# A change to a kernel

A Trainium2 kernel in Tile for eight cores. Each change is traced through the code before it is run; then its result is given, and at the end why.

## The inputs

From the reference program:

~~~python
kernel_name = 'mk_seq_preln_d1_jaxref_r8_396c38'
~~~

The reference program's inputs, by name, type and shape, before any split over the cores:

~~~text
L0_attn_hidden_states: bfloat16 [8, 256, 128]
L0_attn_gate_w: bfloat16 [128, 8]
L0_attn_ln_w: bfloat16 [8, 128]
L0_attn_w_up: bfloat16 [8, 128, 512]
L0_attn_conv_w: bfloat16 [8, 256, 4]
L0_attn_conv_b: bfloat16 [8, 256]
L0_attn_q_w: bfloat16 [8, 64, 4, 4]
L0_attn_k_w: bfloat16 [8, 64, 4, 4]
L0_attn_v_w: bfloat16 [8, 64, 4, 4]
L0_attn_ig_w: bfloat16 [8, 768, 4]
L0_attn_ig_b: bfloat16 [8, 4]
L0_attn_fg_w: bfloat16 [8, 768, 4]
L0_attn_fg_b: bfloat16 [8, 4]
L0_attn_on_w: bfloat16 [8, 256]
L0_attn_skip_w: bfloat16 [8, 256]
L0_attn_w_down: bfloat16 [8, 256, 128]
L0_ffn_router_w: bfloat16 [8, 128]
L0_ffn_w_gate: bfloat16 [8, 128, 256]
L0_ffn_w_up: bfloat16 [8, 128, 256]
L0_ffn_w_down: bfloat16 [8, 256, 128]
~~~

## The kernel

This version passes the check below.

~~~python
import numpy as np
import ml_dtypes
from concourse import mybir
DT = mybir.dt
BF = DT.bfloat16
F16 = DT.float16
F32 = DT.float32
AF = mybir.ActivationFunctionType
OP = mybir.AluOpType
AX = mybir.AxisListType
ET = mybir.EngineType
C, CF = 96, 112
LNEXP, SILU = "natural_log_exp_and_others", "silu_and_others"
PIECES = 4
def input_shard_spec():
    cores = ("core_a", "core_b", "hbm")
    own = {"q_w": 4, "k_w": 4, "v_w": 4, "ig_w": 3, "skip_w": 2, "on_w": 2, "w_down": 3}
    spec = {f"L0_attn_{k}": (cores,) + (None,) * (n - 1) for k, n in own.items()}
    spec["L0_attn_hidden_states"] = (cores, None, None)
    return spec
def _consts():
    p = np.arange(128)
    ident = np.eye(128)
    tri = (p[:, None] <= p[None, :]).astype(float)
    iota2 = np.broadcast_to(np.repeat(np.arange(1, 129), 2)[None, :], (128, 256)).astype(float)
    mask4 = (p[:, None] // 4 == p[None, :] // 4).astype(float)
    cent = np.eye(128) - (p[:, None] // 64 == p[None, :] // 64) / 64.0
    allc = np.concatenate([ident, tri, iota2, mask4, cent], 1)
    n = np.arange(32)
    rep = (n[:, None] == p[None, :] // 4).astype(float)
    reps = np.concatenate([rep] + [rep * (p[None, :] % 4 == b) for b in range(4)], 1)
    bf = ml_dtypes.bfloat16
    return allc.astype(bf), reps.astype(bf)
def kernel(tc, ins, outs):
    nc = tc.nc
    pe, act, dve, gp = nc.tensor, nc.scalar, nc.vector, nc.gpsimd
    g = {k[3:]: v for k, v in ins.items()}
    x_in = g["attn_hidden_states"]
    out = outs[0]
    allc, reps = _consts()
    c_dram = nc.inline_tensor(allc, name="c_all")
    r_dram = nc.inline_tensor(reps, name="c_rep")
    def bc(ap, shape):
        return ap.to_broadcast(shape)
    with tc.sbuf_pool(name="w", bufs=1) as wp, \
            tc.psum_pool(name="ps", bufs=1) as pp, tc.psum_pool(name="pacc", bufs=1) as pa, \
            nc.allow_non_contiguous_dma(reason="layouts"), \
            nc.allow_low_precision(reason="16-bit operands"), \
            tc.manual_schedule():
        def W(name, shape, dt=BF):
            return wp.tile(shape, dt, name=name, tag=name)
        turn = [0]
        def PS(dt=F32, n=512, b=None):
            if b is None:
                b = turn[0] % 6
                turn[0] += 1
            return pp.tile([128, n], dt, name=f"ps{b}", tag=f"ps{b}")
        def load(name, shape, src, eng=None, dst=None):
            t = W(name, shape)
            (eng or nc.sync).dma_start(out=t[:] if dst is None else dst(t), in_=src)
            return t
        act.preload_act_table_set(LNEXP)
        x = load("x", [128, 2, 128], x_in[0].rearrange("(p t) d -> p t d", t=2))
        cst = load("cst", [128, 256], c_dram[:, 0:256])
        gate = load("gate", [128, 8], g["attn_gate_w"][:, :])
        rp = load("rp", [32, 640], r_dram[:, :])
        nat = W("nat", [32, 6, 16])
        for i, nm in ((2, "v"), (1, "k"), (0, "q")):
            nc.sync.dma_start(out=nat[:, 2 * i:2 * i + 2], in_=g[f"attn_{nm}_w"].rearrange("e (f n) o b -> n (e f) (o b)", f=2))
        wup = W("wup", [128, 8, 512])
        wup_src = g["attn_w_up"].rearrange("e d c -> d e c")
        def load_up(i, eng):
            eng.dma_start(out=wup[:, 2 * i:2 * i + 2, :], in_=wup_src[:, 2 * i:2 * i + 2, :])
        cst2 = load("cst2", [128, 512], c_dram[:, 256:768])
        nig = load("nig", [32, 6, 16], g["attn_ig_w"].rearrange("e (c n o) h -> n (e c) (o h)", c=6, o=4))
        load_up(0, nc.sync)
        load_up(1, nc.sync)
        load_up(2, nc.sync)
        load_up(3, nc.sync)
        sko = W("sko", [128, 2, 2])
        nc.sync.dma_start(out=sko[:, 0, :], in_=g["attn_skip_w"].rearrange("e (f p) -> p (e f)", f=2))
        nc.sync.dma_start(out=sko[:, 1, :], in_=g["attn_on_w"].rearrange("e (f p) -> p (e f)", f=2))
        wdn = load("wdn", [128, 2, 128], g["attn_w_down"].rearrange("e (f p) d -> p (e f) d", f=2))
        cw_n = W("cw_n", [16, 512])
        ln_n = W("ln_n", [8, 128])
        cb_n = W("cb_n", [16, 128])
        gp.dma_start(out=ln_n[:], in_=g["attn_ln_w"][:, :])
        gp.dma_start(out=cw_n[:], in_=g["attn_conv_w"].rearrange("e (f p) k -> (e f) (p k)", f=2))
        gp.dma_start(out=cb_n[:], in_=g["attn_conv_b"].rearrange("e (f p) -> (e f) p", f=2))
        igb_n = load("igb_n", [32, 1], g["attn_ig_b"].rearrange("e (h o) -> (e h) o", o=1))
        rw_n = load("rw_n", [8, 128], g["ffn_router_w"][:, :])
        ident, tri = cst[:, 0:128], cst[:, 128:256]
        iota2, mask4, cent = cst2[:, 0:256], cst2[:, 256:384], cst2[:, 384:512]
        ones = W("ones", [128, 512])
        dve.memset(ones[:], 1.0)
        lns = W("lns", [128, 3], F32)
        SQE = float(np.sqrt(2e-5))
        dve.memset(lns[:, 0:1], float(-28.0 * np.log(2.0)))
        dve.memset(lns[:, 1:2], 1e-6 * SQE)
        dve.memset(lns[:, 2:3], 1e-5)
        zl = W("zl", [128, 128])
        gp.memset(zl[:], 0.0)
        fbank = [pa.tile([128, 512], F32, name="fill", tag="fill")]
        def fill(n, cols=512):
            fillb = fbank[0]
            for _ in range(n):
                pe.matmul(fillb[:, 0:cols], lhsT=ones[:, 0:128], rhs=ones[:, 0:cols], start=True, stop=True)
        fill(5)
        def ln_stats(src, tag):
            st = W("st" + tag, [128, 2, 6], F32)
            mv = W("mv" + tag, [128, 2, 2], F32)
            for t in range(2):
                dve.bn_stats(st[:, t, :], src[:, t, :])
            for t in range(2):
                dve.bn_aggr(mv[:, t, :], st[:, t, :])
            return mv
        def route(lps, tag):
            l3 = lps[:, 0:16].rearrange("p (t e) -> p t e", t=2)
            mx = W("mx" + tag, [128, 2, 8], F32)
            mk = W("mk" + tag, [128, 2, 8])
            for t in range(2):
                dve.max(mx[:, t, :], lps[:, 8 * t:8 * t + 8])
            dve.tensor_tensor(mk[:], l3, bc(mx[:, :, 1:2], [128, 2, 8]), OP.is_ge)
            cps = PS()
            pe.matmul(cps[:, 0:8], lhsT=tri, rhs=mk[:, 0, :], start=True, stop=True)
            pe.matmul(cps[:, 8:16], lhsT=tri, rhs=mk[:, 1, :], start=True, stop=False)
            pe.matmul(cps[:, 8:16], lhsT=ones[:, 0:128], rhs=mk[:, 0, :], start=False, stop=True)
            return l3, mx, mk, W("pm" + tag, [128, 2, 8]), cps
        def slot_of(pm, cps, mk):
            dve.tensor_tensor(pm[:].rearrange("p t e -> p (t e)"), cps[:, 0:16], mk[:].rearrange("p t e -> p (t e)"), OP.mult)
        def count_over(cps, cap, tag):
            m = W("cm" + tag, [128, 8], F32)
            dve.max(m[:], cps)
            return m
        def onehot(P, pm, q, cap):
            dve.tensor_tensor(P[:, q],
                              bc(iota2[:, 0:2 * cap].rearrange("p (c e) -> p c e", e=2).unsqueeze(1), [128, 2, cap, 2]),
                              bc(pm[:, :, 2 * q:2 * q + 2].unsqueeze(2), [128, 2, cap, 2]), OP.is_equal)
        def gather(P, xn_, q, cap, b=None):
            gps = PS(b=b)
            for t in range(2):
                pe.matmul(gps[:, 0:2 * cap], lhsT=xn_[:, t, :], rhs=P[:, q, t].rearrange("p c e -> p (c e)"),
                          start=(t == 0), stop=(t == 1))
            return gps[:, 0:2 * cap].rearrange("p (c e) -> p e c", e=2)
        def weigh_p(Pw, P, w_, cap, q, eng):
            for t in range(2):
                eng.tensor_tensor(Pw[:, q, t], P[:, q, t], bc(w_[:, t, 2 * q:2 * q + 2].unsqueeze(1), [128, cap, 2]), OP.mult)
        def make_pt(Pw, PT, cap, q, on_act=True, b=None):
            tp = PS(BF, 1024, b)
            for e in range(2):
                for t in range(2):
                    i = 2 * e + t
                    pe.transpose(tp[0:cap, 128 * i:128 * i + 128], Pw[:, q, t, :, e], ident)
            (act.copy if on_act else dve.tensor_copy)(PT[0:cap, 2 * q:2 * q + 2].rearrange("p e t k -> p (e t k)"), tp[0:cap, 0:512])
        fresh = set()
        def add_mm(bank, o, lhsT, rhs):
            pe.matmul(o, lhsT=lhsT, rhs=rhs, start=bank in fresh, stop=True, skip_group_check=True)
            fresh.discard(bank)
        def scatter_begin():
            ops = pa.tile([128, 512], F32, name="acc", tag="acc")
            fresh.add("acc")
            return ops
        def scatter(ops, PT, y, cap, q):
            for t in range(2):
                for e in (2 * q, 2 * q + 1):
                    add_mm("acc", ops[:, 128 * t:128 * t + 128], PT[0:cap, e, t, :], y[0:cap, e, :])
        natv = nat[:].rearrange("n s (o b) -> n s o b", o=4)
        par = W("par", [128, 40], F32)
        lnw, cw, cb = par[:, 0:8], par[:, 8:24], par[:, 24:40]
        T = W("T", [128, 6, 4])
        Rv = W("Rv", [128, 2, 4])
        m4 = bc(mask4.rearrange("p (n b) -> p n b", b=4).unsqueeze(1), [128, 2, 32, 4])
        BDV = W("BDV", [128, 2, 128])
        my_m = W("my_m", [128, 256], F16)
        my_v = W("my_v", [128, 272])
        my_l = W("my_l", [128, 512])
        own_ps = pa.tile([128, 512], F32, name="acc", tag="acc")
        par_ps = PS(BF, 1024, 4)
        Tq, Rv_, Kx = own_ps[:, 0:24], own_ps[:, 32:40], own_ps[:, 64:96]
        def own_pe1():
            pe.transpose(par_ps[:, 0:8], ln_n[:], ident[0:8, 0:8])
            pe.transpose(par_ps[:, 8:24], cw_n[:].rearrange("q (p k) -> q p k", k=4)[:, :, 3], ident[0:16, 0:16])
            pe.transpose(par_ps[:, 24:40], cb_n[:], ident[0:16, 0:16])
            for o in range(4):
                pe.matmul(Rv_, lhsT=rp[:, 128 + 128 * o:256 + 128 * o], rhs=natv[:, 4:6, o, :], start=(o == 0), stop=(o == 3))
            pe.matmul(Kx, lhsT=rp[:, 0:128], rhs=nat[:, 2:4].rearrange("n s x -> n (s x)"), start=True, stop=True)
            for b in range(4):
                pe.matmul(Tq, lhsT=rp[:, 128 + 128 * b:256 + 128 * b], rhs=natv[:, :, :, b], start=(b == 0), stop=(b == 3))
        def own_dve1():
            dve.tensor_copy(T[:].rearrange("p s o -> p (s o)"), Tq)
            dve.tensor_copy(Rv[:].rearrange("p s b -> p (s b)"), Rv_)
            dve.tensor_tensor(prod[:], bc(T[:, 0:2, :].unsqueeze(2), [128, 2, 4, 4]), Kx.rearrange("p (s o b) -> p s b o", s=2, o=4), OP.mult)
        prod = W("prod", [128, 2, 4, 4], F32)
        Mb = W("Mb", [128, 2, 4], F16)
        def own_dve2():
            dve.tensor_reduce(Mb[:], prod[:], AX.X, OP.add)
            gp.tensor_tensor(my_m[:].rearrange("p (s n b) -> p s n b", s=2, b=4), bc(Mb[:].unsqueeze(2), [128, 2, 32, 4]), m4, OP.mult)
        def own_dve3():
            gp.tensor_tensor(BDV[:].rearrange("p s (n b) -> p s n b", b=4), bc(Rv[:].unsqueeze(2), [128, 2, 32, 4]), m4, OP.mult)
        def own_pe2():
            for f in range(2):
                pe.matmul(own_ps[:, 256 + 128 * f:384 + 128 * f], lhsT=BDV[:, f, :], rhs=cent, start=True, stop=True)
            pe.matmul(own_ps[:, 128:224], lhsT=rp[:, 0:128], rhs=nig[:].rearrange("n c x -> n (c x)"), start=True, stop=True)
        pg = W("pg", [128, 6, 4, 4], F32)
        gr = W("gr", [128, 6, 4], F32)
        def own_dve4():
            dve.tensor_tensor(pg[:], bc(T[:].unsqueeze(2), [128, 6, 4, 4]), own_ps[:, 128:224].rearrange("p (c o h) -> p c h o", c=6, o=4), OP.mult)
        def own_dve5():
            dve.tensor_reduce(gr[:], pg[:], AX.X, OP.add)
        def own_dve7():
            gp.tensor_tensor(my_v[:, 256:264].rearrange("p (f h) -> p f h", f=2), gr[:, 0:2], gr[:, 2:4], OP.add)
            gp.tensor_copy(my_v[:, 264:272].rearrange("p (f h) -> p f h", f=2), gr[:, 4:6])
        def own_dve6():
            for i in range(2):
                gp.tensor_tensor(my_l[:, 256 * i:256 * i + 256].rearrange("p (f d) -> p f d", f=2), wdn[:],
                                 bc(sko[:, i, :].unsqueeze(2), [128, 2, 128]), OP.mult)
        M = W("M", [128, 8, 256], F16)
        VC = W("VC", [128, 8, 272])
        L = W("L", [128, 8, 512])
        fg = W("fg", [128, 8, 256])
        fu = W("fu", [128, 8, 256])
        fd = W("fd", [128, 8, 2, 128])
        def load_late():
            for t in (fg[0:1, 0, 0:1], fu[0:1, 0, 0:1], fd[0:1, 0, 0, 0:1]):
                gp.memset(t, 0.0)
            nc.sync.dma_start(out=fg[:], in_=g["ffn_w_gate"].rearrange("e d c -> d e c"))
            nc.sync.dma_start(out=fu[:], in_=g["ffn_w_up"].rearrange("e d c -> d e c"))
            nc.sync.dma_start(out=fd[:].rearrange("p e f d -> p e (f d)"), in_=g["ffn_w_down"].rearrange("e (p f) d -> p e (f d)", f=2))
        pl = W("pl", [128, 8], F32)
        we = W("we", [128, 2, 8])
        th = W("th", [128, 2, 8], F32)
        we_steps = [
            lambda: act.activation(th[:], dl[:], AF.Tanh),
            lambda: dve.tensor_scalar(th[:], th[:], 0.5, 0.5, OP.mult, OP.add),
            lambda: dve.tensor_tensor(we[:], th[:], mk[:], OP.mult)]
        igb = W("igb", [32, 96])
        rwc = W("rwc", [128, 8], F32)
        identf = W("identf", [128, 128], F32)
        def prep1(t):
            add_mm("accv", t[:, 64:72], rw_n[:], ident[0:8, 0:8])
            for i in range(2):
                add_mm("accv", t[:, 80:88], ones[:, 0:128], mk[:, i, :])
            return t
        mv = ln_stats(x, "a")
        vv = W("vv", [128, 2, 2], F32)
        dve.tensor_scalar(vv[:, 0, :], mv[:, :, 1], 1e-5, None, OP.add)
        dve.tensor_scalar(vv[:, 1, :], mv[:, :, 1], 1.0 + 1e-5, 1e-10, OP.mult, OP.add)
        rr = W("rr", [128, 2, 2], F32)
        act.activation(rr[:], vv[:], AF.Ln)
        act.activation(rr[:], rr[:], AF.Exp, scale=-0.5)
        hm = W("hm", [128, 2])
        gp.memset(hm[:], 0.0)
        gp.memset(hm[0:64, 0:1], 8.0)
        gp.memset(hm[64:128, 1:2], 8.0)
        gp.memset(igb[:], 0.0)
        onesf = W("onesf", [128, 128], F32)
        gp.memset(onesf[:], 1.0)
        xt_ps = PS(BF, 1024)
        for t in range(2):
            pe.transpose(xt_ps[:, 128 * t:128 * t + 128], x[:, t, :], ident)
        gs_ps = PS()
        pe.matmul(gs_ps[:, 0:8], lhsT=ones[:, 0:128], rhs=gate[:], start=True, stop=True)
        fill(7, 128)
        xT = W("xT", [128, 256])
        act.copy(xT[:], xt_ps[:, 0:256])
        gc = W("gc", [128, 8], F32)
        ghl = W("ghl", [128, 2, 8])
        dve.scalar_tensor_tensor(gc[:], gs_ps[:, 0:8], -1.0 / 128.0, gate[:], OP.mult, OP.add)
        dve.scalar_tensor_tensor(ghl[:, 0, :], gs_ps[:, 0:8], -1.0 / 128.0, gate[:], OP.mult, OP.add)
        dve.tensor_tensor(ghl[:, 1, :], gc[:], ghl[:, 0, :], OP.subtract)
        nmr = W("nmr", [128, 2], F32)
        dve.scalar_tensor_tensor(nmr[:], mv[:, :, 0], -1.0, rr[:, 1, :], OP.mult, OP.mult)
        lps = PS()
        for t in range(2):
            for i in range(2):
                pe.matmul(lps[:, 8 * t:8 * t + 8], lhsT=xT[:, 128 * t:128 * t + 128], rhs=ghl[:, i, :], start=(i == 0), stop=(i == 1))
        own_pe1()
        fill(2, 128)
        xn = W("xn", [128, 2, 128], F16)
        for t in range(2):
            act.activation(xn[:, t, :], x[:, t, :], AF.Identity, bias=nmr[:, t:t + 1], scale=rr[:, 1, t:t + 1])
        act.copy(par[:], par_ps[:, 0:40])
        act.preload_act_table_set(SILU)
        l3, mx, mk, pm, cps = route(lps, "a")
        fill(4, 128)
        dl = W("dl", [128, 2, 8], F32)
        hs = W("hs", [128, 2, 1], F32)
        dve.tensor_tensor(hs[:], mx[:, :, 0:1], mx[:, :, 1:2], OP.add)
        own_dve1()
        slot_of(pm, cps, mk)
        dve.scalar_tensor_tensor(dl[:], bc(hs[:], [128, 2, 8]), -0.5, l3, OP.mult, OP.add)
        P = W("Pa", [128, 4, 2, C, 2])
        Pw = W("Pwa", [128, 4, 2, C, 2])
        onehot(P, pm, 0, C)
        dve.tensor_tensor(dl[:], dl[:], bc(rr[:, 0, :].unsqueeze(2), [128, 2, 8]), OP.mult)
        def v4(ps, cap=C):
            return ps[:, 0:4 * cap].rearrange("p (s c) -> p s c", s=4)
        def attn(pm, first, hooks):
            xg = W("xga", [128, 8, C], F16)
            PT = W("PTa", [128, 8, 2, 128])
            accs = []
            sz, Bt, At, vz, sq = (W(n, [128, 16, C]) for n in ("sz", "Bt", "At", "vz", "sq"))
            xm, ca, pr = (W(n, [128, 16, C], F16) for n in ("xm", "ca", "pr"))
            mps, zps, h = {}, {}, hooks
            gvs = {}
            def gatm(q):
                gvs[q] = gather(P, xn, q, C, (5, 0, 5, 0)[q])
            def gat(q):
                dve.tensor_tensor(xg[:, 2 * q:2 * q + 2, :], gvs[q], bc(lnw[:, 2 * q:2 * q + 2].unsqueeze(2), [128, 2, C]), OP.mult)
            def up(q):
                for d, o, b in ((mps, 0, (1, 3, 5, 1)[q]), (zps, 256, (2, 4, 0, 2)[q])):
                    d[q] = PS(b=b)
                    for i in range(4):
                        e, f = 2 * q + i // 2, i % 2
                        pe.matmul(d[q][:, C * i:C * i + C], lhsT=wup[:, e, o + 128 * f:o + 128 * f + 128], rhs=xg[:, e, :], start=True, stop=True)
            def acts(q):
                S = slice(4 * q, 4 * q + 4)
                for i in range(4):
                    s = 4 * q + i
                    act.activation(ca[:, s, :], mps[q][:, C * i:C * i + C], AF.Silu, bias=cb[:, s:s + 1], scale=cw[:, s:s + 1])
                act.activation(sz[:, S, :], v4(zps[q]), AF.Silu)
            def xmc(q):
                dve.tensor_copy(xm[:, 4 * q:4 * q + 4, :], v4(mps[q]))
            def qk(q):
                S = slice(4 * q, 4 * q + 4)
                tp = PS(b=(3, 4, 5, 5)[q])
                for i in range(4):
                    s = 4 * q + i
                    pe.matmul(tp[:, C * i:C * i + C], lhsT=M[:, s // 2, 128 * (s % 2):128 * (s % 2) + 128], rhs=ca[:, s, :], start=True, stop=True)
                dve.scalar_tensor_tensor(pr[:, S, :], v4(tp), 1.0 / 64.0, ca[:, S, :], OP.mult, OP.mult)
            vps = {}
            def vals(q):
                vals_mm(q)
                vals_ev(q)
            def vals_mm(q):
                vps[q] = vp = PS(b=(3, 4, 0, 1)[q])
                for i in range(4):
                    s = 4 * q + i
                    pe.matmul(vp[:, C * i:C * i + C], lhsT=VC[:, s // 2, 128 * (s % 2):128 * (s % 2) + 128], rhs=xm[:, s, :], start=True, stop=True)
            def vals_ev(q):
                vals_dve(q)
                vals_act(q)
            def vals_dve(q):
                S = slice(4 * q, 4 * q + 4)
                vp = vps[q]
                dve.scalar_tensor_tensor(vz[:, S, :], v4(vp), 1.0 / 16.0, sz[:, S, :], OP.mult, OP.mult)
            def vals_act(q):
                S = slice(4 * q, 4 * q + 4)
                vp = vps[q]
                act.activation(sq[:, S, :], v4(vp), AF.Square, scale=1.0 / 16.0)
            def mkb(q):
                S = slice(4 * q, 4 * q + 4)
                gp.tensor_tensor(Bt[:, S, :], ca[:, S, :], sz[:, S, :], OP.mult)
            def half_pts(q, tp):
                for i in range(4):
                    pe.transpose(tp[0:C, 512 * (q % 2) + 128 * i:512 * (q % 2) + 128 * i + 128], Pw[:, q, i % 2, :, i // 2], ident)
                return tp
            def wide(t, s):
                return t[:].rearrange("p s c -> p (s c)")[:, C * s:C * s + (128 if s % 4 < 3 else C)]
            def red(q, src, bank):
                for s in range(4 * q, 4 * q + 4):
                    w = wide(src, s)
                    add_mm(bank, (acc if bank == "acc" else accv)[0:w.shape[1], 2 * s:2 * s + 2], w, hm[:])
            def sig(q):
                for s in range(4 * q, 4 * q + 4):
                    e, f = s // 2, s % 2
                    for t, o in ((ca, 256), (xm, 264)):
                        w = wide(t, s)
                        add_mm("acc", acc[0:w.shape[1], 32 + 4 * e:36 + 4 * e], w, VC[:, e, o + 4 * f:o + 4 * f + 4])
            if not first:
                onehot(P, pm, 0, C)
            gat_fn.append(lambda: gat(3))
            h("own1")
            h("res0")
            onehot(P, pm, 1, C)
            gatm(0)
            gatm(1)
            gat(0)
            up(0)
            onehot(P, pm, 2, C)
            gat(1)
            gatm(2)
            up(1)
            h("we")
            onehot(P, pm, 3, C)
            gat(2)
            gatm(3)
            xmc(1)
            h("own2")
            if not first:
                gat(3)
            acts(0)
            fill(2)
            acts(1)
            up(2)
            fill(1)
            xmc(0)
            xmc(2)
            acts(2)
            up(3)
            xmc(3)
            acts(3)
            h("own4")
            if not first:
                for q in range(4):
                    weigh_p(Pw, P, we, C, q, dve)
            h("m")
            acc = pa.tile([128, 512], F32, name="acc", tag="acc")
            fresh.add("acc")
            qa, ig = acc[0:C, 0:32], acc[0:C, 32:64]
            qk(0)
            qk(1)
            fill(2)
            mkb(0)
            h("pw1")
            red(0, pr, "acc")
            red(1, pr, "acc")
            qk(2)
            fill(1)
            h("vc")
            mkb(1)
            mkb(2)
            mkb(3)
            vals_mm(0)
            vals_dve(0)
            vals_mm(1)
            vals_dve(1)
            sig(0)
            vals_mm(2)
            sig(1)
            qk(3)
            red(2, pr, "acc")
            vv_ = {}
            def vals_pair(q):
                v = vv_[q] = W(f"v{q}", [128, 4, C], F16)
                dve.tensor_scalar(v[:], v4(vps[q]), 1.0 / 16.0, None, OP.mult)
            def vals_sq(q, eng):
                eng.tensor_tensor(sq[:, 4 * q:4 * q + 4, :], vv_[q][:], vv_[q][:], OP.mult)
            def vals_z(q):
                dve.tensor_tensor(vz[:, 4 * q:4 * q + 4, :], vv_[q][:], sz[:, 4 * q:4 * q + 4, :], OP.mult)
            vals_pair(2)
            vals_sq(2, gp)
            h("res")
            h("pw")
            vals_mm(3)
            act.preload_act_table_set(LNEXP)
            sig(2)
            add_mm("acc", acc[:, 32:64], ones[0:32, 0:128], igb[:, 32:64])
            sig(3)
            red(3, pr, "acc")
            en, aq, nn, q2, sv0 = (W(n, [C, 32], F32) for n in ("en", "aq", "nn", "q2", "sv0"))
            dve.tensor_scalar(en[:], ig, -43.0, None, OP.max)
            dve.tensor_scalar(aq[:], qa, -1.0, 1e-6, OP.mult, OP.add)
            vals_pair(3)
            vals_act(0)
            act.activation(en[:], en[:], AF.Exp, scale=-1.0)
            dve.scalar_tensor_tensor(aq[:], qa, 1e-6, aq[:], OP.add, OP.max)
            vals_sq(3, dve)
            vals_act(1)
            act.activation(q2[:], qa, AF.Square)
            dve.scalar_tensor_tensor(nn[:], en[:], 1e-6, aq[:], OP.add, OP.max)
            dve.scalar_tensor_tensor(nn[:], nn[:], 2e-5, nn[:], OP.mult, OP.mult)
            h("late")
            yb = [PS(b=5), PS(b=2)]
            fresh.update((0, 1))
            def yadd(t, e, f, o):
                i = (0, 2, 3, 1)[e // 2]
                w = wide(t, 2 * e + f)
                add_mm(i // 2, yb[i // 2][0:w.shape[1], 256 * (i % 2) + 128 * (e % 2):256 * (i % 2) + 128 * (e % 2) + 128],
                       w, L[:, e, o + 128 * f:o + 128 * f + 128])
            def skip(es):
                for e in es:
                    for f in range(2):
                        yadd(Bt, e, f, 0)
            accv = PS(b=0)
            fresh.add("accv")
            accv_t.append(accv)
            var = accv[0:C, 0:32]
            skip(range(3))
            h("prep1")
            skip(range(3, 6))
            red(0, sq, "accv")
            red(3, sq, "accv")
            red(2, sq, "accv")
            red(1, sq, "accv")
            skip((6, 7))
            tp01 = half_pts(1, half_pts(0, PS(BF, 1024, 1)))
            fill(2)
            dve.tensor_tensor(q2[:], q2[:], var, OP.mult)
            dve.tensor_tensor(nn[:], nn[:], q2[:], OP.add)
            act.activation(nn[:], nn[:], AF.Ln, scale=2.0 ** -65)
            act.activation(sv0[:], nn[:], AF.Exp, scale=-0.5, bias=lns[0:C, 0:1])
            h("prep2")
            vals_z(2)
            vals_z(3)
            h("prep")
            sbs = {}
            def bcast(q):
                sbs[q] = PS(b=(4, 1, 0, 3)[q])
                for i in range(4):
                    s = 4 * q + i
                    for j in range(2):
                        pe.matmul(sbs[q][64 * j:64 * j + 64, C * i:C * i + C], lhsT=bc(sv[:, 2 * s + j:2 * s + j + 1], [C, 64]), rhs=ident[0:C, 0:C], start=True, stop=True)
            sv = W("sv", [C, 32])
            dve.tensor_tensor(sv[:], sv0[:], qa, OP.mult)
            dve.tensor_copy(PT[0:C, 0:2].rearrange("p e t k -> p (e t k)"), tp01[0:C, 0:512])
            dve.tensor_copy(PT[0:C, 2:4].rearrange("p e t k -> p (e t k)"), tp01[0:C, 512:1024])
            sb3 = W("sb3", [128, 4, C])
            for q in (3, 0, 2, 1):
                bcast(q)
            sb1 = W("sb1", [128, 4, C])
            act.copy(sb3[:], v4(sbs[3]))
            act.copy(sb1[:], v4(sbs[1]))
            gp.tensor_tensor(At[:, 12:16, :], sb3[:], vz[:, 12:16, :], OP.mult)
            y = W("ya", [128, 8, 128])
            def down(q):
                S = slice(4 * q, 4 * q + 4)
                if q == 1:
                    dve.tensor_tensor(At[:, S, :], sb1[:], vz[:, S, :], OP.mult)
                elif q != 3:
                    dve.tensor_tensor(At[:, S, :], v4(sbs[q]), vz[:, S, :], OP.mult)
                for e in (2 * q, 2 * q + 1):
                    for f in range(2):
                        yadd(At, e, f, 256)
            def weigh(q, cp=act.copy):
                i = (0, 2, 3, 1)[q]
                cp(y[0:C, 2 * q:2 * q + 2, :].rearrange("p e d -> p (e d)"), yb[i // 2][0:C, 256 * (i % 2):256 * (i % 2) + 256])
            tp23 = half_pts(2, fbank[0][:].bitcast(BF))
            down(0)
            weigh(0)
            half_pts(3, tp23)
            down(2)
            down(1)
            down(3)
            dve.tensor_copy(PT[0:C, 4:8].rearrange("p e t k -> p (e t k)"), tp23[0:C, :])
            act.copy(y[0:C, 2:6, :].rearrange("p e d -> p (e d)"), yb[1][0:C, :])
            weigh(3, dve.tensor_copy)
            ops = scatter_begin()
            for q in (0, 1, 2, 3):
                scatter(ops, PT, y, C, q)
            return ops[:, 0:256].rearrange("p (t d) -> p t d", t=2)
        res = W("res", [128, 2, 128], F32)
        ovc, prep_t, gat_fn, accv_t = [], [], [], []
        def hooks(i):
            if i == "own1":
                own_dve3()
                own_dve2()
                cc.remote_dma_broadcast_einops(M[:], my_m[:], remote_sem=cc.sems[0], repeat="R p f -> S p R f")
            if i == "own2":
                own_pe2()
                own_dve4()
                gat_fn[0]()
                own_dve5()
                dve.tensor_copy(my_v[:, 0:256], own_ps[:, 256:512])
                own_dve7()
                cc.remote_dma_broadcast_einops(VC[:], my_v[:], remote_sem=cc.sems[1], repeat="R p f -> S p R f")
            if i == "own4":
                own_dve6()
                cc.remote_dma_broadcast_einops(L[:], my_l[:], remote_sem=cc.sems[2], repeat="R p f -> S p R f")
                load_late()
                gp.tensor_tensor(igb[:, 32:64], ident[0:32, 0:32], bc(igb_n[:], [32, 32]), OP.mult)
            if i == "we":
                for st in we_steps:
                    st()
                weigh_p(Pw, P, we, C, 0, gp)
            if i == "m":
                cc.wait_inc(cc.sems[0], 16, acquire=[M[:]])
            if i == "vc":
                cc.wait_inc(cc.sems[1], 16, acquire=[VC[:]])
            if i == "pw":
                for q in range(2, 4):
                    weigh_p(Pw, P, we, C, q, gp)
            if i == "prep1":
                prep_t.append(prep1(accv_t[-1]))
            if i == "prep2":
                dve.tensor_copy(pl[:], prep_t[0][:, 64:72])
                ovc.append(count_over(prep_t[0][:, 80:88], C, "a"))
                add_mm("accv", prep_t[0][:, 72:80], onesf[:], pl[:])
            if i == "prep":
                dve.scalar_tensor_tensor(rwc[:], prep_t[0][:, 72:80], -1.0 / 128.0, pl[:], OP.mult, OP.add)
            if i == "pw1":
                weigh_p(Pw, P, we, C, 1, dve)
            if i == "late":
                cc.wait_inc(cc.sems[2], 16, acquire=[L[:]])
            if i == "res0":
                gp.tensor_scalar(a1[:, 0, :], rr[:, 0, :], 1.0, None, OP.add)
                gp.tensor_tensor(a1[:, 1, :], rr[:, 0, :], mv[:, :, 0], OP.mult)
                res_t(0)
            if i == "res":
                res_t(1)
                gp.tensor_copy(identf[:], ident)
        a1 = W("a1", [128, 2, 2], F32)
        def res_t(t):
            gp.tensor_scalar(res[:, t, :], x[:, t, :], a1[:, 0, t:t + 1], a1[:, 1, t:t + 1], OP.mult, OP.subtract)
        with tc.collective(replica_groups=[list(range(8))], shared_outs=[M[:], VC[:], L[:]], sems=3) as cc:
            oa = attn(pm, True, hooks)
        x2 = W("x2", [128, 2, 128], F32)
        for t in range(2):
            dve.tensor_tensor(x2[:, t, :], oa[:, t, :], res[:, t, :], OP.add)
        def ffn_front():
            fill(2, 256)
            x2T = W("x2T", [128, 256], F32)
            lps2 = PS()
            for t in range(2):
                x2t_ps = PS()
                pe.transpose(x2t_ps[:, 0:128], x2[:, t, :], identf[:])
                act.copy(x2T[:, 128 * t:128 * t + 128], x2t_ps[:, 0:128])
            for t in range(2):
                pe.matmul(lps2[:, 8 * t:8 * t + 8], lhsT=x2T[:, 128 * t:128 * t + 128], rhs=rwc[:], start=True, stop=True)
            fill(2)
            mv2 = ln_stats(x2, "f")
            r2 = W("r2", [128, 2], F32)
            act.activation(r2[:], mv2[:, :, 1], AF.Ln, bias=lns[:, 2:3])
            act.activation(r2[:], r2[:], AF.Exp, scale=-0.5)
            nmr2 = W("nmr2", [128, 2], F32)
            l3f, _, mk2, pm2, cps2 = route(lps2, "f")
            dve.scalar_tensor_tensor(nmr2[:], mv2[:, :, 0], -1.0, r2[:], OP.mult, OP.mult)
            xn2 = W("xn2", [128, 2, 128])
            dve.tensor_scalar(xn2[:, 0, :], x2[:, 0, :], r2[:, 0:1], nmr2[:, 0:1], OP.mult, OP.add)
            act.activation(xn2[:, 1, :], x2[:, 1, :], AF.Identity, bias=nmr2[:, 1:2], scale=r2[:, 1:2])
            act.preload_act_table_set(SILU)
            cnt = cps2[:, 16:24]
            pe.matmul(cnt, lhsT=ones[:, 0:128], rhs=mk2[:, 0, :], start=True, stop=False)
            pe.matmul(cnt, lhsT=ones[:, 0:128], rhs=mk2[:, 1, :], start=False, stop=True)
            fill(2)
            fill(1, 256)
            slot_of(pm2, cps2, mk2)
            P2 = W("Pf", [128, 4, 2, CF, 2])
            onehot(P2, pm2, 0, CF)
            ex2 = W("ex2", [128, 2, 8], F32)
            dve.tensor_tensor(ex2[:], l3f, bc(r2[:].unsqueeze(2), [128, 2, 8]), OP.mult)
            act.activation(ex2[:], ex2[:], AF.Tanh, scale=0.5)
            ge = W("ge", [128, 2, 8])
            sg = W("sg", [128, 2, 8], F32)
            sm2 = W("sm2", [128, 2], F32)
            gates = [
                lambda: dve.tensor_scalar(sg[:], ex2[:], 0.5, 0.5, OP.mult, OP.add),
                lambda: dve.tensor_tensor(sg[:], sg[:], mk2[:], OP.mult),
                lambda: dve.tensor_reduce(sm2[:], sg[:], AX.X, OP.add),
                lambda: dve.tensor_scalar(sm2[:], sm2[:], 1e-10, None, OP.add),
                lambda: dve.reciprocal(sm2[:], sm2[:]),
                lambda: dve.tensor_tensor(ge[:], sg[:], bc(sm2[:].unsqueeze(2), [128, 2, 8]), OP.mult)]
            return P2, pm2, cnt, xn2, ge, gates
        def ffn(P2, pm2, xn2, ge, gates, first, mid=lambda i: None):
            xg2 = W("xgf", [128, 8, CF])
            PT2 = W("PTf", [128, 8, 2, 128])
            sl = W("sl", [128, 16, CF])
            hh = W("hh", [128, 16, CF])
            y2 = W("yf", [128, 8, 128])
            gpsd, upsd = {}, {}
            Pw2 = W("Pwf", [128, 4, 2, CF, 2])
            gvs = {}
            def gatm(q):
                gvs[q] = gather(P2, xn2, q, CF)
            def gat(q, on_act=True):
                (act.copy if on_act else dve.tensor_copy)(xg2[:, 2 * q:2 * q + 2, :], gvs[q])
            def up(q):
                for d, w in ((gpsd, fg), (upsd, fu)):
                    d[q] = PS()
                    for i in range(4):
                        e, f = 2 * q + i // 2, i % 2
                        pe.matmul(d[q][:, CF * i:CF * i + CF], lhsT=w[:, e, :].rearrange("p (c f) -> p f c", f=2)[:, f, :], rhs=xg2[:, e, :], start=True, stop=True)
            def silu(q):
                act.activation(sl[:, 4 * q:4 * q + 4, :], v4(gpsd[q], CF), AF.Silu)
            def mul(q):
                S = slice(4 * q, 4 * q + 4)
                dve.tensor_tensor(hh[:, S, :], v4(upsd[q], CF), sl[:, S, :], OP.mult)
            def down(q, on_act=True):
                yp = PS()
                for e2 in range(2):
                    e = 2 * q + e2
                    for f in range(2):
                        pe.matmul(yp[0:CF, 128 * e2:128 * e2 + 128], lhsT=hh[:, 2 * e + f, :], rhs=fd[:, e, f, :], start=(f == 0), stop=(f == 1))
                (act.copy if on_act else dve.tensor_copy)(y2[0:CF, 2 * q:2 * q + 2, :].rearrange("p e d -> p (e d)"), yp[0:CF, 0:256])
            G = list(gates) + [lambda: None] * 6
            if not first:
                onehot(P2, pm2, 0, CF)
            gatm(0)
            onehot(P2, pm2, 1, CF)
            gat(0, False)
            gatm(1)
            fill(1, 256)
            up(0)
            onehot(P2, pm2, 2, CF)
            gat(1)
            G[0]()
            silu(0)
            gatm(2)
            up(1)
            mid(0)
            G[1]()
            onehot(P2, pm2, 3, CF)
            G[2]()
            gat(2)
            gatm(3)
            silu(1)
            mid(1)
            G[3]()
            mul(0)
            G[4]()
            gat(3)
            up(2)
            up(3)
            G[5]()
            mul(1)
            for q in range(2):
                weigh_p(Pw2, P2, ge, CF, q, gp)
            silu(2)
            silu(3)
            down(0)
            weigh_p(Pw2, P2, ge, CF, 2, dve)
            mul(2)
            down(1)
            make_pt(Pw2, PT2, CF, 2)
            weigh_p(Pw2, P2, ge, CF, 3, dve)
            make_pt(Pw2, PT2, CF, 0)
            down(2)
            mul(3)
            ops = scatter_begin()
            make_pt(Pw2, PT2, CF, 3, False, 2)
            down(3)
            make_pt(Pw2, PT2, CF, 1, False, 3)
            scatter(ops, PT2, y2, CF, 2)
            scatter(ops, PT2, y2, CF, 0)
            mid(2)
            scatter(ops, PT2, y2, CF, 3)
            scatter(ops, PT2, y2, CF, 1)
            return ops[:, 0:256].rearrange("p (t d) -> p t d", t=2)
        P2, pm2, cnt, xn2, ge, gates = ffn_front()
        ovr = []
        def check_counts(i):
            if i == 0:
                ovc.append(count_over(cnt, CF, "f"))
            elif i == 1:
                over = W("over", [1, 1], DT.int32)
                dve.scalar_tensor_tensor(over[:], ovc[1][0:1, 0:1], float(C - CF), ovc[0][0:1, 0:1], OP.add, OP.max)
                ovr.append(over)
            else:
                ovr.append(nc.values_load(ovr[0][0:1, 0:1]))
        of = ffn(P2, pm2, xn2, ge, gates, True, check_counts)
        mine = W("mine", [128, 2, 128])
        dve.tensor_tensor(mine[:], of, x2[:], OP.add)
        with tc.If(ovr[1] > C):
            for off in range(C, 256, C):
                pmo = W("pmo", [128, 2, 8])
                dve.tensor_scalar(pmo[:], pm[:], -float(off), None, OP.add)
                oa = attn(pmo, False, lambda i: None)
                dve.tensor_tensor(x2[:], oa, x2[:], OP.add)
            P2, pm2, cnt, xn2, ge, gates = ffn_front()
            x3 = W("x3", [128, 2, 128], F32)
            dve.tensor_copy(x3[:], x2[:])
            for off in range(0, 256, CF):
                pmo2 = W("pmo2", [128, 2, 8])
                dve.tensor_scalar(pmo2[:], pm2[:], -float(off), None, OP.add)
                of = ffn(P2, pmo2, xn2, ge, gates if off == 0 else [], False)
                dve.tensor_tensor(x3[:], of, x3[:], OP.add)
            dve.tensor_copy(mine[:], x3[:])
        H = 128 // PIECES
        every = [W(f"every{i}", [H, 8, 256]) for i in range(PIECES)]
        minep = mine[:].rearrange("p t d -> p (t d)")
        with tc.collective(replica_groups=[list(range(8))], shared_outs=[t[:] for t in every], sems=PIECES) as cc:
            for i in range(PIECES):
                cc.remote_dma_broadcast_einops(every[i][:], minep[H * i:H * i + H], remote_sem=cc.sems[i], repeat="R p f -> S p R f")
            for i in range(PIECES):
                cc.wait_inc(cc.sems[i], 16, acquire=[every[i][:]])
        ov_ = out[:, :, :].rearrange("r (p t) d -> p r (t d)", p=128)
        for i in range(PIECES):
            nc.sync.dma_start(out=ov_[H * i:H * i + H], in_=every[i][:])
~~~

## The check

Each version is built for the chip and then run in the instruction-level simulator with its race detector on. The run must end, and the outputs must be finite and agree with the reference within bounds. A version can fail by a data race, a semaphore race, a deadlock, NaN or inf, wrong values, a read of memory that it has not written, or a refusal by the build. The simulator fills memory that was never written with NaN and refuses most reads of bytes that still belong to an earlier tile. Tile gives a tile its slot at its first write; tiles of one tag take their slots in the order in which the code first writes them, while other ready work may be reordered; a deadlock over slots is found when the kernel is built. The race detector takes semaphore waits and drains, with what follows from them, as order. Queue order serves between TensorE's matmuls and transposes, except in the row-tile case below; on another engine it does not order a compute instruction's write after an earlier compute instruction's read, whatever the distance. It also counts as data races, when nothing orders them, two engines on one PSUM bank and 32-partition quadrant, reads included; two matmuls from different row tiles of one tiling mode into one bank and quadrant; and two Pool instructions in which different Q7 cores both read or both write the same 16 partitions, the cores being counted from each operand's start partition. A wait on an engine's compute instruction covers its earlier compute instructions. Most reads of SBUF or PSUM bytes last written under another tensor's name are refused, padding included.

## Change 1, to the kernel above

~~~diff
--- before.py
+++ after.py
@@ -132,8 +132,8 @@
             m = W("cm" + tag, [128, 8], F32)
             dve.max(m[:], cps)
             return m
-        def onehot(P, pm, q, cap):
-            dve.tensor_tensor(P[:, q],
+        def onehot(P, pm, q, cap, eng=None):
+            (eng or dve).tensor_tensor(P[:, q],
                               bc(iota2[:, 0:2 * cap].rearrange("p (c e) -> p c e", e=2).unsqueeze(1), [128, 2, cap, 2]),
                               bc(pm[:, :, 2 * q:2 * q + 2].unsqueeze(2), [128, 2, cap, 2]), OP.is_equal)
         def gather(P, xn_, q, cap, b=None):
@@ -449,14 +449,14 @@
             sig(3)
             red(3, pr, "acc")
             en, aq, nn, q2, sv0 = (W(n, [C, 32], F32) for n in ("en", "aq", "nn", "q2", "sv0"))
+            vals_pair(3)
             dve.tensor_scalar(en[:], ig, -43.0, None, OP.max)
             dve.tensor_scalar(aq[:], qa, -1.0, 1e-6, OP.mult, OP.add)
-            vals_pair(3)
             vals_act(0)
+            vals_act(1)
             act.activation(en[:], en[:], AF.Exp, scale=-1.0)
+            vals_sq(3, dve)
             dve.scalar_tensor_tensor(aq[:], qa, 1e-6, aq[:], OP.add, OP.max)
-            vals_sq(3, dve)
-            vals_act(1)
             act.activation(q2[:], qa, AF.Square)
             dve.scalar_tensor_tensor(nn[:], en[:], 1e-6, aq[:], OP.add, OP.max)
             dve.scalar_tensor_tensor(nn[:], nn[:], 2e-5, nn[:], OP.mult, OP.mult)
@@ -480,23 +480,22 @@
             h("prep1")
             skip(range(3, 6))
             red(0, sq, "accv")
+            red(1, sq, "accv")
             red(3, sq, "accv")
             red(2, sq, "accv")
-            red(1, sq, "accv")
             skip((6, 7))
             tp01 = half_pts(1, half_pts(0, PS(BF, 1024, 1)))
-            fill(2)
             dve.tensor_tensor(q2[:], q2[:], var, OP.mult)
             dve.tensor_tensor(nn[:], nn[:], q2[:], OP.add)
             act.activation(nn[:], nn[:], AF.Ln, scale=2.0 ** -65)
             act.activation(sv0[:], nn[:], AF.Exp, scale=-0.5, bias=lns[0:C, 0:1])
             h("prep2")
+            fill(1)
             vals_z(2)
             vals_z(3)
-            h("prep")
             sbs = {}
             def bcast(q):
-                sbs[q] = PS(b=(4, 1, 0, 3)[q])
+                sbs[q] = PS(b=(4, 0, 1, 3)[q])
                 for i in range(4):
                     s = 4 * q + i
                     for j in range(2):
@@ -506,7 +505,8 @@
             dve.tensor_copy(PT[0:C, 0:2].rearrange("p e t k -> p (e t k)"), tp01[0:C, 0:512])
             dve.tensor_copy(PT[0:C, 2:4].rearrange("p e t k -> p (e t k)"), tp01[0:C, 512:1024])
             sb3 = W("sb3", [128, 4, C])
-            for q in (3, 0, 2, 1):
+            h("prep")
+            for q in (3, 0, 1, 2):
                 bcast(q)
             sb1 = W("sb1", [128, 4, C])
             act.copy(sb3[:], v4(sbs[3]))
@@ -633,13 +633,13 @@
             ge = W("ge", [128, 2, 8])
             sg = W("sg", [128, 2, 8], F32)
             sm2 = W("sm2", [128, 2], F32)
+            den = W("den", [128, 2], F32)
             gates = [
-                lambda: dve.tensor_scalar(sg[:], ex2[:], 0.5, 0.5, OP.mult, OP.add),
-                lambda: dve.tensor_tensor(sg[:], sg[:], mk2[:], OP.mult),
+                lambda: dve.scalar_tensor_tensor(sg[:], ex2[:], 1.0, mk2[:], OP.add, OP.mult),
                 lambda: dve.tensor_reduce(sm2[:], sg[:], AX.X, OP.add),
-                lambda: dve.tensor_scalar(sm2[:], sm2[:], 1e-10, None, OP.add),
-                lambda: dve.reciprocal(sm2[:], sm2[:]),
-                lambda: dve.tensor_tensor(ge[:], sg[:], bc(sm2[:].unsqueeze(2), [128, 2, 8]), OP.mult)]
+                lambda: dve.tensor_scalar(den[:], sm2[:], 2e-10, None, OP.add),
+                lambda: dve.reciprocal(den[:], den[:]),
+                lambda: dve.tensor_tensor(ge[:], sg[:], bc(den[:].unsqueeze(2), [128, 2, 8]), OP.mult)]
             return P2, pm2, cnt, xn2, ge, gates
         def ffn(P2, pm2, xn2, ge, gates, first, mid=lambda i: None):
             xg2 = W("xgf", [128, 8, CF])
@@ -675,6 +675,7 @@
             G = list(gates) + [lambda: None] * 6
             if not first:
                 onehot(P2, pm2, 0, CF)
+            onehot(P2, pm2, 3, CF, gp)
             gatm(0)
             onehot(P2, pm2, 1, CF)
             gat(0, False)
@@ -689,26 +690,24 @@
             up(1)
             mid(0)
             G[1]()
-            onehot(P2, pm2, 3, CF)
-            G[2]()
             gat(2)
             gatm(3)
             silu(1)
+            G[2]()
             mid(1)
             G[3]()
+            G[4]()
+            for q in range(2):
+                weigh_p(Pw2, P2, ge, CF, q, gp)
             mul(0)
-            G[4]()
             gat(3)
             up(2)
             up(3)
-            G[5]()
+            weigh_p(Pw2, P2, ge, CF, 2, dve)
             mul(1)
-            for q in range(2):
-                weigh_p(Pw2, P2, ge, CF, q, gp)
             silu(2)
             silu(3)
             down(0)
-            weigh_p(Pw2, P2, ge, CF, 2, dve)
             mul(2)
             down(1)
             make_pt(Pw2, PT2, CF, 2)
~~~

### Trace

1. Hunks, in the diff's order.
 - `onehot` gains `eng=None`, using `(eng or dve)`.
 - Tail of the score section: `vals_pair(3)` precedes the `en`/`aq` writes, `vals_act(1)` precedes the Exp, and `vals_sq(3, dve)` precedes the second `aq` write. Buffers: v3, sq, en, aq; banks ps1, ps3, ps4, acc.
 - `red(1, sq, ...)` moves to second place (accv, ps0). `fill(2)` goes; `fill(1)` comes after `h("prep2")`.
 - `h("prep")` moves below the two PT copies; `bcast` banks become (4, 0, 1, 3) and the order 3, 0, 1, 2.
 - Gates: new tile `den`, six lambdas become five, constant 2e-10.
 - `ffn`: `onehot(P2, pm2, 3, CF, gp)` moves first, gate calls are renumbered, and the gp `weigh_p` for q=0,1 and the dve one for q=2 move up.

2. Score tail. Does `vals_pair(3)` read a written bank? `vals_mm(3)` writes vps[3] in ps1 above it, before `sig(2)`, and `W("v3")` is first written by `vals_pair` itself. `vals_sq(3, dve)` reads v3 afterwards. `vals_act(1)` reads vps[1] in ps4, filled by `vals_mm(1)`. The Square runs after `act.preload_act_table_set(LNEXP)` in both orders, as `vals_act(0)` did. `en`: the DVE max is still above the Exp; `aq`: first write above the second; `nn` follows both. Tile supplies the cross-engine waits on these declared tiles.

3. Reuse of those banks. `accv = PS(b=0)` follows vps[2], whose only reader is `vals_pair(2)`, above `h("res")`. `PS(BF, 1024, 1)` follows vps[3], read only by `vals_pair(3)`. Each reader stands above the next tile's first write in the code.

4. `red` order. Does a changed order move the start flag or mix columns? "accv" is consumed from `fresh` by `prep1`: `add_mm("accv", t[:, 64:72], ...)` has start=True and is emitted before any `red`. Every later accv matmul has start False. `red(q)` for s=4q..4q+3 targets columns 2s:2s+2: q=0 gives 0..7, q=1 gives 8..15, q=3 gives 24..31. These are disjoint, on columns whose bits the start cleared, so each first matmul there overwrites. That matches the PSUM rule in the Trainium skill: without `first_mm`, a clear bit means overwrite. `wide` for s=4q+2 reads 128 columns, running into s=4q+3; for s=4q+3 only 96, so it stays inside q, whose sq is complete.

5. Fills. `fill` writes `fbank[0]`, which nobody reads as data until `half_pts(2, fbank[0][:].bitcast(BF))`. The new `fill(1)` sits above that on the same PE queue; `tp23` columns 0..511 and 512..1023 are then overwritten by `half_pts(2)` and `half_pts(3)` before the DVE copy. No wait was attached to the removed fills.

6. `h("prep")` moved. It reads `prep_t[0][:, 72:80]`, which is accv in ps0, and writes `rwc`. The matmul into 72:80 is in `prep2`, above. Does any new write to ps0 now come before that read? `bcast` in order: q=3 writes ps3, q=0 writes ps4, q=1 writes ps0, q=2 writes ps1. `h("prep")` stands above the whole loop, so bcast(1) is a later tile of tag ps0 and waits for the release of accv, whose readers are `var`, `pl`, the count and `prep`. ps1: `tp01` is read by the two PT copies, also above the loop, before bcast(2). ps3 held vps[0], read by `vals_dve(0)` and `vals_act(0)`; ps4 held vps[1], read by `vals_dve(1)` and `vals_act(1)`. All are above.

7. Could step 6 form a wait cycle? DVE order: sv, PT copy, PT copy, prep. The prep read waits on a PE matmul emitted in `prep2`, before `fill(1)`; that matmul waits only on `pl`, a DVE copy earlier still. PE's bcast(1) waits on prep; nothing that prep needs stands behind bcast(1). The chain runs one way. `rwc` is first read in `ffn_front`, after attn. In the If branch the hooks are empty and accv has only `var` as reader.

8. `sbs` consumers: sb3 copies sbs[3], sb1 copies sbs[1], `down(0)` reads ps4, `down(2)` reads ps1. The lookup is by q, so the bank swap follows it. Each 4*96=384 fp32 columns fits one bank of 512.

9. Gates arithmetic. Old: sg=(0.5t+0.5)m, ge=sg/(Σ+1e-10). New: `scalar_tensor_tensor(sg, ex2, 1.0, mk2, add, mult)` gives (t+1)m, twice the old; the denominator is 2Σ+2e-10, also twice. The ratio is equal. `den` is written by `tensor_scalar` before `reciprocal` in place and before the `ge` product. It is [128, 2] F32, 8 bytes plus padding.

10. Are all five gates run, in order? G[0] after `gat(1)`, G[1] after `mid(0)`, G[2] after `silu(1)`, G[3] and G[4] after `mid(1)`. Indices 0..4, all called, G[4] writing `ge` just above the gp `weigh_p`. With `gates=[]` the six None-lambdas serve and `ge` persists from off=0.

11. `onehot` on Pool. Operands: P2 output, iota2 and pm2, all SBUF bf16, start partition 0, 128 partitions; no PSUM. Free dims [2, 112, 2]. Are three free dims and broadcasts usable on gp? `own_dve2` already issues `gp.tensor_tensor` over [128, 2, 32, 4] with a stride-0 operand. `is_equal` as an op is new on gp; the Trainium skill does not say which ALU ops Pool lacks. Values reach at most 256 in bf16 or, with an offset, small integers, exact in fp32 compute, so the result is 0 or 1.

12. Ordering of P2[:, 3]. `pm2` comes from `slot_of` in `ffn_front`, or from the DVE `pmo2`, both above. `gatm(3)` on PE reads after it. On the second loop trip (off=112) the gp write follows the prior trip's PE gather and the dve `weigh_p` 3; both are tracked accesses to one tile, so Tile waits. Neighbours on Pool: the next are `weigh_p` 0 and 1, reading P2[:, 0] and P2[:, 1], written by DVE; both Pool operand sets begin at partition 0, so core k keeps its own 16.

13. Bank rotation in `ffn`: PS() calls are still gatm0, gatm1, up0 twice, gatm2, up1 twice, gatm3, up2, up3, downs and make_pts. `mid(0)` still reads cnt where it did, `mul(0)` is still before `up(2)`, `mul(1)` after `up(3)`. `make_pt(…, 2)` follows the dve `weigh_p` 2, and `make_pt(…, 0)` follows the gp one.

14. Weighing. No fault is found on the printed lines. The riskiest new access is bcast(1) into ps0 over accv, closed by `h("prep")` standing above `for q in (3, 0, 1, 2):`. A smaller doubt is whether the builder takes `is_equal` on Pool, where no page and no earlier line gives that op. The forecast is a pass.

Verdict before the run: it passes the check (chance of passing: 86 in 100).

### Result

The version was refused by the build.

~~~text
AssertionError: tensor_tensor on nc.gpsimd: is_equal with in0 dt.bfloat16, in1 dt.bfloat16 and out dt.bfloat16 has no Pool-engine datapath: with a floating-point out the Pool engine runs only pow, or add, subtract and mult on floating-point inputs (neuron-cc: NCC_IBIR766 "the Pool engine only supports pow/add/subtract/mult for float TensorTensor", or NCC_IXCG966 / NCC_IXCG083 when in0 is a 32- or 64-bit integer); use nc.vector.tensor_tensor
~~~

## Trying a fix

The message refuses `tensor_tensor` on `nc.gpsimd` with `is_equal`, in0, in1 and out all bfloat16: with a floating-point out, Pool runs only pow, or add, subtract and mult on floating-point inputs. The change's `onehot(P2, pm2, 3, CF, gp)` selects Pool through `(eng or dve)`; `iota2`, `pm2` and `P2` are BF tiles, and the op is `OP.is_equal`. Steps 11 and 14 raised this as a doubt but forecast a pass. As a `tensor_tensor`, the comparison has to run on VectorE, as the message advises. Dropping only the argument keeps the early position and every other line. Moving the call back would undo more than the fault, and an arithmetic substitute on Pool would need several instructions. All other `onehot` calls default to `dve`; the printed `gp.tensor_tensor` calls use only add or mult.

~~~diff
--- before.py
+++ after.py
@@ -676,5 +676,5 @@
             if not first:
                 onehot(P2, pm2, 0, CF)
-            onehot(P2, pm2, 3, CF, gp)
+            onehot(P2, pm2, 3, CF)
             gatm(0)
             onehot(P2, pm2, 1, CF)
~~~

The fourth one-hot is now the same VectorE instruction as the other three. It reads `pm2` and `iota2`, both complete, and writes `P2[:, 3]` above `gatm(3)`, so no wait can close a cycle; on later trips Tile still orders it after the old readers. No tile or space is added. The remaining risk is a fault hidden by the early refusal, in the bank swap, the moved `prep` or the gates; steps 6 to 10 hold on recount. Chance of passing: 93 in 100.

The patched version passed the check.

The run confirms that the build takes the comparison on VectorE and that no second fault that the check reports was hidden; it was not a run on a chip. The patch cures the fault for the check and gives up only the move of this one-hot to Pool. After `G[1]()`, its old place, would also be above `gatm(3)`. The forecast's "steps 6 to 10 hold" is too wide: the `prep2` matmul of step 7 also reads `onesf`.

## Why change 1 failed

The rule comes from the message: on Pool, a `tensor_tensor` with a floating-point out has only a few arithmetic ops, and a comparison is not among them. Before change 1, `onehot` always issued on `dve`, and no other printed call of `onehot` passes `eng`. No slot, semaphore or data value plays a part.

On a chip. The build refuses this version, so no program exists and nothing reaches a chip.

The trace in hindsight. Step 11 reached the place but closed it wrongly. It called `is_equal` new on gp, took the legality of the access shape from `own_dve2`, whose op is `OP.mult`, and then settled on values being exact in fp32, which says nothing of whether the engine has the op. Step 14 kept the point as "a smaller doubt" and ranked the ps0 reuse above it.

The passing kernel gave a hint: its `gp.tensor_tensor` calls use mult or add, while both `is_equal` and `is_ge` run on `dve`. That absence is no proof, but it left the op without a precedent and the doubt as the largest one open.

The failing build did not test the other steps. The patched version keeps the rest of change 1 and passed.

Two steps were worded too broadly, without changing their conclusions. Step 4 lets `prep1` take the start of accv before any `red`; that holds only where the hooks run. In the If branch the hooks are empty, so the first matmul of `red(0, sq, "accv")` has start=True and clears the bank's bits. Step 7 says that the matmul in `prep2` waits only on `pl`; it also reads `onesf`, written by a Pool memset, and follows the DVE read in `count_over` of the same bank. Both stand earlier in the code, so no cycle arises.

To carry over. When a `tensor_tensor` moves to Pool, check its op and output dtype as well as its memory and shape: by the message, a floating-point out allows only pow, or add, subtract and mult on floating-point inputs, so a `tensor_tensor` comparison such as `is_equal` into bf16 must stay on the Vector engine.
